# Spectral GNN plus LSTM kernel: first layer's chunk loop run in pairs over two buffer sets and two PSUM bank sets, and the Sturm pivot recurrence issued at full width

A Trainium2 kernel in raw Bass, reviewed for correctness before it was run.

## The reference

~~~python
import numpy as np
import jax
import jax.numpy as jnp
def _softmax(x, axis=-1):
    return jax.nn.softmax(x, axis=axis)
def _gelu(x):
    return jax.nn.gelu(x, approximate=True)
def _silu(x):
    return jax.nn.silu(x)
def _sigmoid(x):
    return jax.nn.sigmoid(x)
def _layernorm(x, axis=-1, eps=1e-05):
    m = jnp.mean(x, axis=axis, keepdims=True)
    v = jnp.var(x, axis=axis, keepdims=True)
    return (x - m) / jnp.sqrt(v + eps)
def _scatter_add(tgt, idx, src, axis=0):
    return tgt.at[idx].add(src)
def _segment_sum(src, seg, n):
    return jax.ops.segment_sum(src, seg, n)
kernel_name = 'mk_adj_resnorm_d2_adj_r2_095f83'
def setup_inputs(seed: int=0):
    np.random.seed(seed)
    _w = jnp.asarray
    def _rec_inputs():
        import jax
        import jax.numpy as jnp
        _gk = jax.random.key(seed)
        x = -0.0003929 + 0.9999 * jax.random.normal(jax.random.fold_in(_gk, 1), (32, 256, 128), jnp.float32)
        _w = (1.0 + jnp.arange(256, dtype=jnp.float32)) ** (-0.5)
        _w = _w / _w.mean()
        _pij = jnp.clip(0.015625 * _w[:, None] * _w[None, :], 0.0, 1.0)
        _a = jax.random.uniform(jax.random.fold_in(_gk, 2), (256, 256)) < _pij
        _a = jnp.logical_or(_a, jnp.swapaxes(_a, -1, -2))
        _a = jnp.logical_or(_a, jnp.eye(256, dtype=bool))
        _af = _a.astype(jnp.float32)
        _d = jnp.maximum(_af.sum(-1), 1.0) ** (-0.5)
        _af = _af * _d[..., :, None] * _d[..., None, :]
        adj = _af
        return (x, adj)
    x, adj = _rec_inputs()
    def _L0_gnn_setup():
        import jax, jax.numpy as jnp
        import numpy as np
        B, N, D_IN, HID, D_OUT = (64, 512, 128, 128, 128)
        key = jax.random.key(seed)
        kf, ka, kw1, kw2 = jax.random.split(key, 4)
        features = jax.random.normal(kf, (B, N, D_IN), dtype=jnp.float32)
        A = jax.random.uniform(ka, (N, N), dtype=jnp.float32)
        A = 0.5 * (A + A.T)
        lim1 = float(np.sqrt(6.0 / (D_IN + HID)))
        lim2 = float(np.sqrt(6.0 / (HID + D_OUT)))
        W1 = jax.random.uniform(kw1, (D_IN, HID), minval=-lim1, maxval=lim1, dtype=jnp.float32)
        b1 = jnp.zeros((HID,), jnp.float32)
        W2 = jax.random.uniform(kw2, (HID, D_OUT), minval=-lim2, maxval=lim2, dtype=jnp.float32)
        b2 = jnp.zeros((D_OUT,), jnp.float32)
        return {'features': features, 'A': A, 'W1': W1, 'b1': b1, 'W2': W2, 'b2': b2}
    _L0_gnn_all = _L0_gnn_setup()
    _L0_gnn_in = {k: v for k, v in _L0_gnn_all.items() if k in ('W1', 'b1', 'W2', 'b2')}
    del _L0_gnn_all
    def _L1_gnn_setup():
        import jax, jax.numpy as jnp
        import numpy as np
        B, T, D, H = (64, 1024, 128, 128)
        MAX_SKIP = 4
        def _lstm_last(Wih, Whh, bih, bhh, xs):
            N, _, Hd = xs.shape
            bias = bih + bhh
            def step(carry, x_t):
                h, c = carry
                g = x_t @ Wih.T + h @ Whh.T + bias
                i, f, gg, o = jnp.split(g, 4, axis=-1)
                c = jax.nn.sigmoid(f) * c + jax.nn.sigmoid(i) * jnp.tanh(gg)
                h = jax.nn.sigmoid(o) * jnp.tanh(c)
                return ((h, c), None)
            init = (jnp.zeros((N, Hd), xs.dtype), jnp.zeros((N, Hd), xs.dtype))
            (h_last, _), _ = jax.lax.scan(step, init, jnp.swapaxes(xs, 0, 1))
            return h_last
        key = jax.random.key(seed)
        ks = jax.random.split(key, 8)
        s = 0.05
        x = jax.random.normal(ks[0], (B, T, D), jnp.float32)
        adj = jax.random.uniform(ks[1], (T, T), jnp.float32) / T
        Wg0 = jax.random.normal(ks[2], (D, H), jnp.float32) * s
        bg0 = jnp.zeros((H,), jnp.float32)
        Wg1 = jax.random.normal(ks[3], (H, H), jnp.float32) * s
        bg1 = jnp.zeros((H,), jnp.float32)
        Wih = jax.random.normal(ks[4], (MAX_SKIP, 4 * H, H), jnp.float32) * s
        Whh = jax.random.normal(ks[5], (MAX_SKIP, 4 * H, H), jnp.float32) * s
        bih = jax.random.normal(ks[6], (MAX_SKIP, 4 * H), jnp.float32) * s
        bhh = jax.random.normal(ks[7], (MAX_SKIP, 4 * H), jnp.float32) * s
        return dict(x=x, adj=adj, Wg0=Wg0, bg0=bg0, Wg1=Wg1, bg1=bg1, Wih=Wih, Whh=Whh, bih=bih, bhh=bhh)
    _L1_gnn_all = _L1_gnn_setup()
    _L1_gnn_in = {k: v for k, v in _L1_gnn_all.items() if k in ('Wg0', 'bg0', 'Wg1', 'bg1', 'Wih', 'Whh', 'bih', 'bhh')}
    del _L1_gnn_all
    return {'x': x, 'adj': adj, 'L0_gnn_W1': _L0_gnn_in['W1'], 'L0_gnn_b1': _L0_gnn_in['b1'], 'L0_gnn_W2': _L0_gnn_in['W2'], 'L0_gnn_b2': _L0_gnn_in['b2'], 'L1_gnn_Wg0': _L1_gnn_in['Wg0'], 'L1_gnn_bg0': _L1_gnn_in['bg0'], 'L1_gnn_Wg1': _L1_gnn_in['Wg1'], 'L1_gnn_bg1': _L1_gnn_in['bg1'], 'L1_gnn_Wih': _L1_gnn_in['Wih'], 'L1_gnn_Whh': _L1_gnn_in['Whh'], 'L1_gnn_bih': _L1_gnn_in['bih'], 'L1_gnn_bhh': _L1_gnn_in['bhh']}
def reference(x, adj, L0_gnn_W1, L0_gnn_b1, L0_gnn_W2, L0_gnn_b2, L1_gnn_Wg0, L1_gnn_bg0, L1_gnn_Wg1, L1_gnn_bg1, L1_gnn_Wih, L1_gnn_Whh, L1_gnn_bih, L1_gnn_bhh):
    import jax
    import jax.numpy as jnp
    def _L0_gnn_ref(features, A, W1, b1, W2, b2):
        import jax, jax.numpy as jnp
        import numpy as np
        B, N, D_IN, HID, D_OUT = (64, 512, 128, 128, 128)
        deg = jnp.sum(A, axis=0) + jnp.sum(A, axis=1) - jnp.diagonal(A)
        d_inv_sqrt = jnp.where(deg > 0, jax.lax.rsqrt(deg), 0.0)
        L = jnp.diag(deg) - A
        L_norm = d_inv_sqrt[:, None] * L * d_inv_sqrt[None, :]
        _, U = jnp.linalg.eigh(L_norm)
        agg = jnp.einsum('mn,bnd->bmd', U.T, features)
        h = jax.nn.relu(agg @ W1 + b1)
        out = h @ W2 + b2
        return jnp.einsum('nm,bmd->bnd', U, out)
    def _L1_gnn_ref(x, adj, Wg0, bg0, Wg1, bg1, Wih, Whh, bih, bhh):
        import jax, jax.numpy as jnp
        import numpy as np
        B, T, D, H = (64, 1024, 128, 128)
        MAX_SKIP = 4
        def _lstm_last(Wih, Whh, bih, bhh, xs):
            N, _, Hd = xs.shape
            bias = bih + bhh
            def step(carry, x_t):
                h, c = carry
                g = x_t @ Wih.T + h @ Whh.T + bias
                i, f, gg, o = jnp.split(g, 4, axis=-1)
                c = jax.nn.sigmoid(f) * c + jax.nn.sigmoid(i) * jnp.tanh(gg)
                h = jax.nn.sigmoid(o) * jnp.tanh(c)
                return ((h, c), None)
            init = (jnp.zeros((N, Hd), xs.dtype), jnp.zeros((N, Hd), xs.dtype))
            (h_last, _), _ = jax.lax.scan(step, init, jnp.swapaxes(xs, 0, 1))
            return h_last
        h = jax.nn.relu(jnp.einsum('ts,bsh->bth', adj, x @ Wg0 + bg0))
        h = jax.nn.relu(jnp.einsum('ts,bsh->bth', adj, h @ Wg1 + bg1))
        Bv, Tv, Hd = h.shape
        for p in range(1, MAX_SKIP + 1):
            nw = Tv // p
            wins = h[:, :nw * p, :].reshape(Bv * nw, p, Hd)
            last = _lstm_last(Wih[p - 1], Whh[p - 1], bih[p - 1], bhh[p - 1], wins)
            idx = jnp.arange(nw) * p + (p - 1)
            h = h.at[:, idx, :].set(last.reshape(Bv, nw, Hd))
        return h
    x = _layernorm(x + _L0_gnn_ref(x, adj, L0_gnn_W1, L0_gnn_b1, L0_gnn_W2, L0_gnn_b2), axis=-1)
    x = _layernorm(x + _L1_gnn_ref(x, adj, L1_gnn_Wg0, L1_gnn_bg0, L1_gnn_Wg1, L1_gnn_bg1, L1_gnn_Wih, L1_gnn_Whh, L1_gnn_bih, L1_gnn_bhh), axis=-1)
    return x
_drawn_inputs = setup_inputs
def setup_inputs(seed=0):
    import zlib
    import numpy as np
    out = dict(_drawn_inputs(seed))
    spreads = {'L0_gnn_b1': (0.0, 0.1),
     'L0_gnn_b2': (0.0, 0.1),
     'L1_gnn_bg0': (0.0, 0.8),
     'L1_gnn_bg1': (0.0, 0.8)}
    factors = {'L1_gnn_Wg0': 8.0,
     'L1_gnn_Wg1': 8.0,
     'L1_gnn_Wih': 8.0,
     'L1_gnn_Whh': 8.0,
     'L1_gnn_bih': 2.849,
     'L1_gnn_bhh': 2.902}
    for name, (base, spread) in spreads.items():
        noise = np.random.default_rng([zlib.crc32(name.encode()), seed]).standard_normal(out[name].shape)
        drawn = base * np.exp(spread * noise) if base else spread * noise
        out[name] = jnp.asarray(drawn.astype(out[name].dtype))
    for name, factor in factors.items():
        out[name] = (out[name] * factor).astype(out[name].dtype)
    return out
~~~

## The kernel before

This version passed the check below.

Parts that the change does not touch are left out, as marked.

~~~python
from contextlib import ExitStack
import concourse.bass as bass
from concourse import mybir
ALU = mybir.AluOpType
ACT = mybir.ActivationFunctionType
F32 = mybir.dt.float32
AX_X = mybir.AxisListType.X
P = 128
T = 2
N = T * P
LN_EPS = 1e-5
TINY = 1e-30
POINTS = 7
ROUNDS = 6
BIG = 1e38
FLOOR = 1e-37
DEFLATE = 8.0 * 2.0 ** -24
class Chain:
    def __init__(self, engine, sem, base=0):
        self.engine, self.sem, self.base, self.n = engine, sem, base, 0
    def post(self, ins):
        self.n += 1
        ins.then_inc(self.sem, 1)
    def wait(self, n):
        self.engine.wait_ge(self.sem, self.base + n)
    def __call__(self, ins):
# ... lines 27 to 29 left out
def spectral_lstm_kernel(nc, x, adj, W1, b1, W2, b2, Wg0, bg0, Wg1, bg1, Wih, Whh, bih, bhh, out, DEBUG=None):
    B = x.shape[0]
    with ExitStack() as ctx:
        def sb(name, shape, dt=F32):
            return ctx.enter_context(nc.sbuf_tensor(name, shape, dt))
        def sem(name):
            return ctx.enter_context(nc.semaphore(name))
        banks = [ctx.enter_context(nc.psum_tensor(f"bank{i}", [P, 512], F32)) for i in range(8)]
        GR = 4
        H = P // 2
# ... lines 40 to 44 left out
        A = sb("A", [P, T, N + 1])
        I_vec = sb("I_vec", [P, T, N + 1])
        I_ = I_vec[:, :, 0:N]
# ... lines 48 to 52 left out
        QT = sb("QT", [P, T, N])
# ... lines 54 to 56 left out
        U = sb("U", [P, T, N])
        UT = sb("UT", [P, T, N])
        S = sb("S", [P, T, N])
# ... lines 60 to 71 left out
        NB = sb("NB", [P, N])
# ... lines 73 to 75 left out
        VP = [sb(f"VP{i}", [P, 4, T]) for i in range(2)]
# ... lines 77 to 86 left out
        F = GR * POINTS
        GRID = H * F
# ... lines 89 to 114 left out
        Z = sb("Z", [P, T, N])
        ZT = sb("ZT", [P, T, N])
# ... lines 117 to 126 left out
        D = P
        C = B // 8
        CHUNKS = B // C
        CW = C * D
        xs = sb("xs", [P, T, B * D])
        G = sb("G", [P, T, B * D])
# ... lines 133 to 139 left out
        WT = [sb("WihT", [P, 16, P]), sb("WhhT", [P, 16, P])]
        bstage = sb("bstage", [16, 2, P])
        bias = sb("bias", [P, 16])
        xst = sb("xst", [P, T, CW])
        xT = sb("xT", [P, T, CW])
        xw = sb("xw", [P, T, CW])
        Ub2 = sb("Ub2", [P, T, D])
        rsumU = sb("rsumU", [P, T])
        rl = sb("rl", [P, T, CW])
        urT = sb("urT", [P, C, N])
        st6 = sb("st6", [P, T * C, 6])
        mvc = sb("mvc", [P, T * C, 2])
        MV = sb("MV", [P, T, B, 2])
        rstd = sb("rstd", [P, T, B])
        rsq = sb("rsq", [P, T, B])
        spare = iter(G[:].rearrange("p t n -> p (t n)")[:, i * T * CW:(i + 1) * T * CW] for i in range(8))
        def tiles(flat):
            return flat.rearrange("p (t n) -> p t n", t=T)
        def sequences(flat):
            return flat.rearrange("p (c n) -> p c n", c=C)
        x1c = [xst, tiles(next(spare))]
        h1 = [rl, tiles(next(spare))]
        xws = [xw, tiles(next(spare))]
        axT = [urT, sequences(next(spare))]
        ahT = [sequences(next(spare)) for _ in range(2)]
        hc = [sequences(next(spare)) for _ in range(2)]
        dx_flat = dx[:].rearrange("p n f -> p (n f)")
        q_flat = q[:].rearrange("p n f -> p (n f)")
        gates, cell, prod, tcell = [], [], [], []
        for flat in (dx_flat, q_flat):
            gates.append(flat[:, 0:2048].rearrange("p (g c) -> p g c", g=4))
            for i, buf in enumerate((cell, prod, tcell)):
                buf.append(flat[:, 2048 + 512 * i:2560 + 512 * i])
        hid = [m[:].rearrange("p t n -> p (t n)") for m in (junk, qtmp)]
        JOBS = []
        for half in range(2):
            JOBS.append((1, 0, lambda h, half=half: h.rearrange("p c n -> p (c n)")[:, half * 512:(half + 1) * 512],
                         True, (512,)))
        for wd in (2, 3, 4):
            nw = N // wd
            for s_ in range(wd):
                JOBS.append((wd, s_, lambda h, s_=s_, wd=wd, nw=nw: h[:, :, s_:s_ + (nw - 1) * wd + 1:wd],
                             s_ == wd - 1, (C, nw)))
        NJ = len(JOBS)
        GATES = [3 if s_ == 0 else 4 for _, s_, _, _, _ in JOBS]
        NG = sum(GATES)
        PAIRS = CHUNKS // 2
        def jobs_before(i, k, s):
            return i * 2 * NJ + 2 * k + s
        def acts_before(i, k, s):
            return i * 2 * NG + 2 * sum(GATES[:k]) + s * GATES[k]
        def prods_before(i, k, s):
            later = [2 if step else 0 for _, step, _, _, _ in JOBS]
            return i * 2 * sum(later) + 2 * sum(later[:k]) + s * later[k]
        def shaped(flat, shape):
            n = 1
# ... lines 196 to 257 left out
        ZT_ready = sem("ZT_ready")
        ZT_saved = sem("ZT_saved")
        Uraw_ready = sem("Uraw_ready")
        Uraw_saved = sem("Uraw_saved")
        gram_ready = sem("gram_ready")
        gram_saved = sem("gram_saved")
        U_ready = sem("U_ready")
        U_saved = sem("U_saved")
        stored = sem("stored")
        PHASES = [(k * 64, (k + 1) * 64, k * 64) for k in range(4)]
        HH = (24, 21)
        def hh_before(j, t0):
            return j * HH[0] if t0 == 0 else j * HH[1] + P * (HH[0] - HH[1])
        def qtmp_before(j, t0):
            return j * 2 if t0 == 0 else j + P
        MS_FIRST = 4 * (P - 1) + 10
        MS_LINKS = MS_FIRST + 3
        QC = P // 4
        def pivots_done(i):
            return 2 + 4 * i
        CONSTS = 8 + POINTS
        block = ctx.enter_context(nc.Block())
        @block.sync
        def _(sp):
            sp.dma_start(adj_sb[:], adj.rearrange("(t p) n -> p t n", p=P)).then_inc(loaded_adj, 16)
            for dst, src in ((W1s, W1), (W2s, W2), (Wg0s, Wg0), (Wg1s, Wg1)):
                sp.dma_start(dst[:], src).then_inc(w_loaded, 16)
            sp.dma_start(b1_bc[:], b1.partition_broadcast(P)).then_inc(w_loaded, 16)
            sp.dma_start(b2_bc[:], b2.partition_broadcast(P)).then_inc(w_loaded, 16)
            for k in range(C):
                sp.dma_start(bg0_row[:, k, :], bg0.unsqueeze(0)).then_inc(w_loaded, 16)
            sp.dma_start(bg1_row[:], bg1.unsqueeze(0)).then_inc(w_loaded, 16)
            for w_, (src, bsrc) in enumerate(((Wih, bih), (Whh, bhh))):
                sp.dma_start(wstage[w_].rearrange("p (k d) -> p k d", k=16),
                             src.rearrange("w (g r) d -> r (w g) d", r=P)).then_inc(gw_loaded, 16)
                sp.dma_start(bstage[:, w_, :], bsrc.rearrange("w (g r) -> (w g) r", r=P)).then_inc(gw_loaded, 16)
            for t in range(T):
                sp.dma_start(xs[:, t, :].rearrange("p (b d) -> p b d", b=B),
                             x[:, t * P:(t + 1) * P, :].rearrange("b p d -> p b d")).then_inc(x_loaded, 16)
            if not DEBUG:
                with sp.Fori(0, CHUNKS) as c:
                    sp.wait_ge(out_ready, (c + 1) * T * C)
                    for t in range(T):
                        sp.dma_start(out[bass.ds(c * C, C), t * P:(t + 1) * P, :].rearrange("b p d -> p b d"),
                                     xs[:, t, bass.ds(c * CW, CW)].rearrange("p (b d) -> p b d", b=C)
                                     ).then_inc(stored, 16)
                sp.wait_ge(stored, 16 * T * CHUNKS)
            if DEBUG:
                sp.wait_ge(U_saved, 2)
# ... lines 307 to 379 left out
        def _(act):
            act.wait_ge(consts, CONSTS)
            for k in range(8):
                act.wait_ge(wT_ready, k + 1)
                nc.scalar.activation(WT[k // 4][:, k % 4 * 4:k % 4 * 4 + 4, :].rearrange("p k d -> p (k d)"),
                                     banks[4 + k % 4][:, :], ACT.Copy).then_inc(wT_saved, 1)
            act.wait_ge(rsum_ready, 2)
            nc.scalar.activation(bias[:], banks[3][:, 256:272], ACT.Copy).then_inc(rsum_saved, 1)
            for k in range(2):
                nc.scalar.activation(rsum_row[:, k, :], banks[3][0:1, 0:N], ACT.Copy).then_inc(rsum_saved, 1)
            act.wait_ge(deg_ready, 1)
            nc.scalar.activation(rowC[:], rowB[:], ACT.Sqrt).then_inc(degroot_ready, 1)
            for j0, j1, c0 in PHASES:
                t0 = c0 // P
                with act.Fori(j0 // 2, j1 // 2) as half_j:
                    for odd in range(2):
                        n = act.snap(half_j * 2 + (odd + 1))
# ... lines 397 to 400 left out
                        for src, dst in ((A, col_A), (I_vec, col_I), (below, col_below)):
                            nc.scalar.activation(dst[:, t0:T], src[:, t0:T, bass.ds(j + 1, 1)].squeeze(2),
                                                 ACT.Copy).then_inc(cols_ready, 1)
                        act.wait_ge(nrv_ready, n)
                        act.wait_ge(qrow_ready, act.snap(half_j * 2 + (odd + 2)))
                        act.wait_ge(QT_done, qtmp_before(j, t0) + 1)
                        for t in range(t0, T):
                            nc.scalar.activation(qtmp[:, t, :], banks[5][:, 0:N], ACT.Copy,
                                                 scale=parts_of[1 - odd][:, 0, t:t + 1]).then_inc(qtmp_ready, 1)
            act.wait_ge(x_loaded, 16 * T)
            with act.Fori(0, CHUNKS) as c:
                for t in range(T):
                    nc.scalar.activation(xst[:, t, :], xs[:, t, bass.ds(c * CW, CW)], ACT.Copy).then_inc(xst_ready, 1)
                for t in range(T):
                    act.wait_ge(xT_ready, c * T + t + 1)
                    nc.scalar.activation(xT[:, t, :], banks[1 + t][:, :], ACT.Copy).then_inc(xT_saved, 1)
                for t in range(T):
                    act.wait_ge(G_ready, c * T + t + 1)
                    nc.scalar.activation(G[:, t, bass.ds(c * CW, CW)], banks[3 + t][:, :],
                                         ACT.Copy).then_inc(G_saved, 1)
            act.wait_ge(Znorm_ready, 1)
            nc.scalar.activation(zr[:, 0:2], nsq[:], ACT.Sqrt).then_inc(Zroot_ready, 1)
            with act.Fori(0, CHUNKS) as c:
                for t in range(T):
                    act.wait_ge(aggb_ready, 1 + c * T + t + 1)
                    nc.scalar.activation(rl[:, t, :], rl[:, t, :], ACT.Relu).then_inc(relu_ready, 1)
                for t in range(T):
                    act.wait_ge(ur_ready, c * T + t + 1)
                    nc.scalar.activation(urT[:, 2 * t:2 * t + 2, :].rearrange("p c n -> p (c n)"),
                                         banks[2 + t][:, :], ACT.Copy).then_inc(ur_saved, 1)
            act.wait_ge(x1_stats, 1)
            nc.scalar.activation(rsq[:], MV[:, :, :, 1], ACT.Sqrt, bias=eps_col[:, 0:1]).then_inc(x1_root, 1)
            with act.Fori(0, PAIRS) as i:
                for s in range(2):
                    if s == 0:
                        act.wait_ge(x1c_ready, (i + 1) * 2 * T * C)
                    for t in range(T):
                        nc.scalar.activation(x1c[s][:, t, :], xs[:, t, bass.ds(i * (2 * CW) + s * CW, CW)],
                                             ACT.Copy).then_inc(x1s_ready, 1)
                for s in range(2):
                    for t in range(T):
                        act.wait_ge(ax_ready, (i * 2 + s) * T + t + 1)
                        nc.scalar.activation(axT[s][:, 2 * t:2 * t + 2, :].rearrange("p c n -> p (c n)"),
                                             banks[4 * s + 2 + t][:, :], ACT.Copy).then_inc(ax_saved, 1)
                for s in range(2):
                    for t in range(T):
                        act.wait_ge(h1_ready, (i * 2 + s) * T + t + 1)
                        nc.scalar.activation(h1[s][:, t, :], banks[4 * s + t][:, :], ACT.Relu).then_inc(h1_saved, 1)
                for s in range(2):
                    for t in range(T):
                        act.wait_ge(ah_ready, (i * 2 + s) * T + t + 1)
                        nc.scalar.activation(ahT[s][:, 2 * t:2 * t + 2, :].rearrange("p c n -> p (c n)"),
                                             banks[4 * s + 2 + t][:, :], ACT.Copy).then_inc(ah_saved, 1)
                for s in range(2):
                    for t in range(T):
                        act.wait_ge(h2_ready, (i * 2 + s) * T + t + 1)
                        nc.scalar.activation(hc[s][:, 2 * t:2 * t + 2, :].rearrange("p c n -> p (c n)"),
                                             banks[4 * s + t][:, :], ACT.Relu).then_inc(h2_saved, 1)
                for k, (wd, step, _, _, shape) in enumerate(JOBS):
                    for s in range(2):
# ... lines 461 to 476 left out
        def _(pe):
# ... lines 478 to 509 left out
            ins.then_inc(rsum_ready, 1)
            nc.tensor.transpose(banks[3][:, 256:272], bstage[:, 0, :], ident[0:16, 0:16]).then_inc(rsum_ready, 1)
            pe.wait_ge(rsum_saved, 3)
            for j0, j1, c0 in PHASES:
# ... lines 514 to 534 left out
            with pe.Fori(0, CHUNKS) as c:
# ... lines 536 to 541 left out
                for t in range(T):
# ... lines 543 to 548 left out
                    ins.then_inc(G_ready, 1)
            pe.wait_ge(G_saved, 1 + CHUNKS * T)
            def search_products(n):
                pe.wait_ge(last_ready, n)
                nc.tensor.matmul(banks[6][:, 0:F], swap[:], last[:], start=True, stop=True).then_inc(partner_ready, 1)
                pe.wait_ge(count_ready, n)
                nc.tensor.matmul(banks[7][:, 0:F], pair[:], cnt[:], start=True, stop=True).then_inc(total_ready, 1)
            search_products(1)
            pe.wait_ge(spread_ready, 1)
            for k in range(4):
                nc.tensor.matmul(banks[k][:, 0:GRID // 4], ones[:],
                                 spread_cnt[:, k * (H // 4):(k + 1) * (H // 4), :].rearrange("p h f -> p (h f)"),
                                 start=True, stop=True).then_inc(allcnt_ready, 1)
            with pe.Fori(0, ROUNDS - 1) as r:
                search_products(pe.snap(r + 2))
            pe.wait_ge(q_ready, 1)
            for k in range(2):
                nc.tensor.matmul(banks[6 + k][:, :], swap[:], q4[:, k * 512:(k + 1) * 512], start=True,
                                 stop=True).then_inc(qswap_ready, 1)
            pe.wait_ge(amax_ready, 2)
            nc.tensor.matmul(banks[0][:, 0:2], ones[:], pv[:, 0:2], start=True, stop=True).then_inc(alam_ready, 1)
            pe.wait_ge(Z_ready, T)
            for t in range(T):
                for s in range(T):
                    ins = nc.tensor.transpose(banks[t][:, s * P:(s + 1) * P], Z[:, s, t * P:(t + 1) * P], ident[:])
                ins.then_inc(ZT_ready, 1)
            pe.wait_ge(ZT_saved, 2)
            def square(bank, lhsT, rhs):
                for m in range(T):
                    for k in range(T):
                        ins = nc.tensor.matmul(banks[bank][:, m * N:(m + 1) * N], lhsT[:, k, m * P:(m + 1) * P],
                                               rhs[:, k, :], start=(k == 0), stop=(k == T - 1))
                return ins
            square(2, QT, ZT).then_inc(Uraw_ready, 1)
            square(3, ZT, QT).then_inc(Uraw_ready, 1)
            pe.wait_ge(Uraw_saved, 2)
            square(4, U, U).then_inc(gram_ready, 1)
            pe.wait_ge(gram_saved, 1)
            square(5, UT, Xp).then_inc(U_ready, 1)
            square(6, Xp, UT).then_inc(U_ready, 1)
            pe.wait_ge(U_saved, 2)
            with pe.Fori(0, CHUNKS) as c:
                pe.wait_ge(aggb_ready, 1 + c * T)
                for m in range(T):
                    for k in range(T):
                        ins = nc.tensor.matmul(banks[m][:, :], U[:, k, m * P:(m + 1) * P],
                                               G[:, k, bass.ds(c * CW, CW)], start=(k == 0), stop=(k == T - 1))
                    ins.then_inc(agg_ready, 1)
                pe.wait_ge(relu_ready, (c + 1) * T)
                for b in range(C):
                    o = banks[2 + b // 2][:, b % 2 * N:(b % 2 + 1) * N]
                    for k in range(T):
                        ins = nc.tensor.matmul(o, rl[:, k, b * P:(b + 1) * P], UT[:, k, :], start=(k == 0),
                                               stop=(k == T - 1))
                    if b % 2:
                        ins.then_inc(ur_ready, 1)
                pe.wait_ge(ur_saved, (c + 1) * T)
                pe.wait_ge(y_used, 1 + c * T)
                for t in range(T):
                    for b in range(C):
                        ins = nc.tensor.matmul(banks[4 + t][:, b * P:(b + 1) * P], urT[:, b, t * P:(t + 1) * P],
                                               W2s[:], start=True, stop=True)
                    ins.then_inc(y_ready, 1)
            def gate_products(k, s, which, rhs, start, stop):
                wd, step, _, _, shape = JOBS[k]
                for g_ in (0, 2, 1, 3):
                    if g_ == 1 and step == 0:
                        continue
                    ins = nc.tensor.matmul(shaped(banks[4 * s + g_][:, :], shape),
                                           WT[which][:, 4 * (wd - 1) + g_, :], rhs, start=start, stop=stop)
                return ins
            def times_adj(src, s, done):
                for b in range(C):
                    o = banks[4 * s + 2 + b // 2][:, b % 2 * N:(b % 2 + 1) * N]
                    for k in range(T):
                        ins = nc.tensor.matmul(o, src[:, k, b * P:(b + 1) * P], adjT[:, k, :], start=(k == 0),
                                               stop=(k == T - 1))
                    if b % 2:
                        ins.then_inc(done, 1)
            with pe.Fori(0, PAIRS) as i:
                for s in range(2):
                    pe.wait_ge(x1s_ready, (i * 2 + s + 1) * T)
                    times_adj(x1c[s], s, ax_ready)
                for s in range(2):
                    pe.wait_ge(ax_saved, (i * 2 + s + 1) * T)
                    pe.wait_ge(x2_ready, 1 + i * (2 * T))
                    for t in range(T):
                        nc.tensor.matmul(banks[4 * s + t][:, :], rsum_row[:, 0, t * P:(t + 1) * P],
                                         bg0_row[:].rearrange("o c d -> o (c d)"), start=True, stop=False,
                                         skip_group_check=True)
                        for b in range(C):
                            ins = nc.tensor.matmul(banks[4 * s + t][:, b * P:(b + 1) * P],
                                                   axT[s][:, b, t * P:(t + 1) * P], Wg0s[:], start=False,
                                                   stop=(b == C - 1), skip_group_check=True)
# ... lines 643 to 646 left out
                for s in range(2):
                    pe.wait_ge(ah_saved, (i * 2 + s + 1) * T)
                    for t in range(T):
                        nc.tensor.matmul(banks[4 * s + t][:, :], bg1_row[:], rsum_row[:].rearrange("o c n -> o (c n)"),
                                         start=True, stop=False)
                        nc.tensor.matmul(banks[4 * s + t][:, :], Wg1s[:],
                                         ahT[s][:, 2 * t:2 * t + 2, :].rearrange("p c n -> p (c n)"),
                                         start=False, stop=True).then_inc(h2_ready, 1)
                for k, (wd, step, seq, _, shape) in enumerate(JOBS):
                    for s in range(2):
# ... lines 657 to 675 left out
        def _(dve):
            V = nc.vector
# ... lines 678 to 716 left out
            for j0, j1, c0 in PHASES:
                t0, w = c0 // P, N - c0
                ts = slice(t0, T)
                with dve.Fori(j0 // 2, j1 // 2) as half_j:
                    for odd in range(2):
# ... lines 722 to 737 left out
                        times_column(t0)
                        hh.wait(1)
                        hh.post(V.tensor_scalar(sgh[:], a_lead, 0.0, -0.5, ALU.is_ge, ALU.add))
                        at_sgh = hh.n
                        dve.wait_ge(root_ready, n)
                        hh.post(V.reciprocal(sm[:, 0:1], root))
                        hh.wait(at_sgh)
                        hh.post(V.tensor_scalar(signed_sr[:], sr[:], sgh[:, 0:1], None, ALU.mult))
                        at_signed = hh.n
                        if t0 == 0:
                            times_column(1)
                        hh.wait(at_signed)
                        hh.post(V.scalar_tensor_tensor(out=nb, in0=sm[:, 0:1], scalar=signed_sr[:, 0:1],
                                                       in1=signed_sr[:, 1:2], op0=ALU.mult, op1=ALU.add))
                        at_nb = hh.n
                        hh.post(V.tensor_scalar(flag[:], sigma, TINY, None, ALU.is_gt))
                        dve.wait_ge(cols_ready, 3 * n)
                        hh.wait(at_nb)
                        V.scalar_tensor_tensor(out=vec_col[:, ts], in0=col_I[:, ts], scalar=nb, in1=vec_col[:, ts],
                                               op0=ALU.mult, op1=ALU.add).then_inc(v_ready, 1)
# ... lines 758 to 764 left out
                        V.tensor_scalar(vp[:, 0, ts], vec_col[:, ts], 1.0, None, ALU.mult).then_inc(v_kept, 1)
                        hh.wait(at_h)
                        hh.post(V.reciprocal(sm[:, 3:4], sm[:, 2:3]))
                        at_rh = hh.n
# ... lines 769 to 771 left out
                        hh.post(V.tensor_tensor(vp[:, 2:4, ts], vp[:, 0:2, ts],
                                                col_below[:, ts].unsqueeze(1).to_broadcast([P, 2, T - t0]), ALU.mult))
                        hh.wait(at_rh)
                        hh.post(V.tensor_scalar(sm[:, 4:5], sm[:, 3:4], flag[:, 0:1], -1.0, ALU.mult, ALU.mult))
                        at_minus = hh.n
                        hh.post(V.tensor_tensor(base_col[:, ts], col_A[:, ts], col_below[:, ts], ALU.mult))
                        minus_rh = sm[:, 4:5]
                        dve.wait_ge(qtmp_ready, 1 + qtmp_before(j, t0))
                        hh.wait(at_minus)
                        V.tensor_scalar(parts[:, :, ts], vp[:, :, ts], minus_rh, None, ALU.mult).then_inc(nrv_ready, 1)
                        hh.post(V.tensor_scalar(sm[:, 6:7], v_lead, minus_rh, None, ALU.mult))
# ... lines 783 to 786 left out
                        at_lead = hh.n
                        hh.wait(at_lead - 2)
                        dve.wait_ge(prow_ready, n)
                        hh.post(V.tensor_scalar(sm[:, 7:8], prow[:, w:w + 1], sm[:, 6:7], prow[:, lead], ALU.mult,
# ... lines 791 to 793 left out
                        at_g = hh.n
                        hh.wait(at_k)
                        V.scalar_tensor_tensor(out=vec_col[:, ts], in0=parts[:, 2, ts], scalar=sm[:, 7:8],
                                               in1=base_col[:, ts], op0=ALU.mult, op1=ALU.add).then_inc(a_ready, 1)
                        hh.post(V.tensor_scalar(NB[:, bass.ds(j, 1)], nb, 1.0, None, ALU.mult))
                        hh.wait(at_g)
                        hh.post(V.scalar_tensor_tensor(out=s2[:, ts], in0=parts[:, 0, ts], scalar=sm[:, 5:6],
                                                       in1=parts[:, 1, ts], op0=ALU.mult, op1=ALU.add))
# ... lines 802 to 806 left out
                        for t in range(t0, T):
                            hh.wait(first + 1 + t - t0)
                            ins = V.scalar_tensor_tensor(out=A[:, t, c0:N], in0=arow[:, 0:w],
                                                         scalar=s2[:, t:t + 1], in1=A[:, t, c0:N],
# ... lines 811 to 838 left out
                                        op0=ALU.mult, op1=ALU.add))
            for g in range(GR):
                link(V.tensor_scalar(lo[:, g:g + 1], sm[:, 4:5], 1.0, None, ALU.mult))
            link(V.tensor_tensor_scan(out=steps_row[:], data0=ones[:, 0:F], data1=ones[:, 0:F], initial=0.0,
                                      op0=ALU.add, op1=ALU.bypass))
            link(V.tensor_scalar(sm[:, 0:1], eigidx[:, 0:1], float(F), None, ALU.mult))
            link(V.tensor_scalar(steps_row[:], steps_row[:], sm[:, 0:1], 1.0 / (GRID + 1), ALU.add, ALU.mult))
            link(V.memset(dd[:, 0:1], 0.0))
            link(V.memset(e2d[:, 0:1], 0.0))
            link(V.tensor_copy(dd[0:H, :], d_row[0:H, :]))
            link(V.tensor_copy(dd[H:P, :], d_row[H:P, ::-1]))
            link(V.tensor_copy(e2d[0:H, 1:N], e2s[0:H, 1:N]))
            link(V.tensor_copy(e2d[H:P, 1:N], e2s[H:P, N - 1:0:-1]))
            V.tensor_scalar(pts[:], steps_row[:], width[:, 0:1], lo[:, 0:1], ALU.mult, ALU.add).then_inc(pts_ready, 1)
            def pivots(chain, steps, shifted, pivot, width_, quarter=None):
                halves = (slice(0, width_ // 2), slice(width_ // 2, width_))
                for i in range(1, steps):
                    if quarter and i % QC == 0:
                        quarter(i // QC)
                    for s in halves:
                        if i > 1:
                            chain.wait(chain.n - 1)
                        chain.post(V.reciprocal(inv[:, s], pivot(i - 1)[:, s]))
                    for s in halves:
                        chain.wait(chain.n - 1)
                        chain.post(V.scalar_tensor_tensor(out=pivot(i)[:, s], in0=inv[:, s], scalar=e2d[:, i:i + 1],
                                                          in1=shifted(i)[:, s], op0=ALU.mult, op1=ALU.add))
                chain.wait(chain.n)
            def count_below(ms, n, cells):
                dve.wait_ge(pts_ready, n)
                ms(V.tensor_tensor(dx[:, 0:QC, :], dd[:, 0:QC].unsqueeze(2).to_broadcast([P, QC, F]),
                                   pts[:].unsqueeze(1).to_broadcast([P, QC, F]), ALU.subtract))
                ms(V.tensor_copy(q[:, 0, :], dx[:, 0, :]))
                pivots(ms, P, lambda i: dx[:, i, :], lambda i: q[:, i, :], F,
                       lambda c: dve.wait_ge(dx_ready, 3 * (n - 1) + c))
                V.tensor_scalar(last[:], q[:, P - 1, :], -BIG, BIG, ALU.max, ALU.min).then_inc(last_ready, 1)
                dve.wait_ge(last_ready, n)
                ms.post(V.tensor_scalar(q[:, 3 * QC:P, :], q[:, 3 * QC:P, :], 0.0, None, ALU.is_lt))
                ms.post(V.tensor_scalar(gneg[:], last[:], 0.0, None, ALU.is_lt))
                ms.wait(ms.n - 1)
                dve.wait_ge(negative_ready, n)
                ms(V.tensor_reduce(cnt[:], q[:, 2 * QC:P, :].rearrange("p n f -> p f n"), AX_X, ALU.add))
                dve.wait_ge(partner_ready, n)
                ms(V.reciprocal(inv[:], banks[6][:, 0:F]))
                ms(V.scalar_tensor_tensor(out=inv[:], in0=inv[:], scalar=e2s[:, P:P + 1], in1=last[:],
                                          op0=ALU.mult, op1=ALU.add))
                ms(V.tensor_scalar(inv[:], inv[:], 0.0, None, ALU.is_lt))
                ms(V.tensor_tensor(inv[:], inv[:], gneg[:], ALU.subtract))
                V.scalar_tensor_tensor(out=cnt[:], in0=inv[:], scalar=lower_half[:, 0:1], in1=cnt[:],
                                       op0=ALU.mult, op1=ALU.add).then_inc(count_ready, 1)
                ms(V.tensor_scalar(width[:], width[:], 1.0 / cells, None, ALU.mult))
                dve.wait_ge(total_ready, n)
            def step_up(ms):
                ms(V.scalar_tensor_tensor(out=lo[:], in0=moved[:], scalar=width[:, 0:1], in1=lo[:],
                                          op0=ALU.mult, op1=ALU.add))
            ms = Chain(dve, ms_link)
            count_below(ms, 1, GRID + 1)
            assert ms.n == MS_FIRST, ms.n
# ... lines 897 to 981 left out
            K = N // 16 - 1
# ... lines 983 to 1044 left out
            V.scalar_tensor_tensor(out=Xp[:].rearrange("p t n -> p (t n)"), in0=banks[4][:, :], scalar=-0.5,
                                   in1=wk[:].rearrange("p t n -> p (t n)"), op0=ALU.mult,
                                   op1=ALU.add).then_inc(gram_saved, 1)
            for i, dst in enumerate((U, UT)):
                dve.wait_ge(U_ready, i + 1)
                V.tensor_copy(dst[:].rearrange("p t n -> p (t n)"), banks[5 + i][:, :]).then_inc(U_saved, 1)
            net = Chain(dve, net_link)
            dve.wait_ge(U_saved, 2)
            dve.wait_ge(w_loaded, 16 * (7 + C))
            for t in range(T):
                net(V.tensor_reduce(rsumU[:, t:t + 1], U[:, t, :], AX_X, ALU.add))
                net(V.tensor_scalar(Ub2[:, t, :], b2_bc[:], rsumU[:, t:t + 1], None, ALU.mult))
            before = net.n
            def stats(chain, c, xw=xw):
                for t in range(T):
                    for b in range(C):
                        V.bn_stats(st6[:, t * C + b, :], xw[:, t, b * D:(b + 1) * D]).then_inc(chain.sem, 1)
                        chain.n += 1
                dve.wait_ge(chain.sem, chain.base + chain.n)
                for t in range(T):
                    V.tensor_scalar(xs[:, t, bass.ds(c * CW, CW)], xw[:, t, :], 1.0, None,
                                    ALU.mult).then_inc(chain.sem, 1)
                for i in range(T * C):
                    V.bn_aggr(mvc[:, i, :], st6[:, i, :]).then_inc(chain.sem, 1)
                chain.n += T + T * C
                dve.wait_ge(chain.sem, chain.base + chain.n)
                chain(V.tensor_scalar(MV[:, :, bass.ds(c * C, C), :].rearrange("p t c k -> p t (c k)"),
                                      mvc[:].rearrange("p (t c) k -> p t (c k)", t=T), 1.0, None, ALU.mult))
            def over_batches(tile):
                return tile.unsqueeze(1).to_broadcast([P, C, D])
            STATS = 2 * T * C + T + 1
            with dve.Fori(0, CHUNKS) as c:
                net = Chain(dve, net_link, before + c * (T + STATS))
                for t in range(T):
                    dve.wait_ge(agg_ready, c * T + t + 1)
                    V.tensor_tensor(rl[:, t, :].rearrange("p (c d) -> p c d", c=C),
                                    banks[t][:, :].rearrange("p (c d) -> p c d", c=C), over_batches(b1_bc[:]),
                                    ALU.add).then_inc(aggb_ready, 1)
                for t in range(T):
                    dve.wait_ge(y_ready, c * T + t + 1)
                    here = xs[:, t, bass.ds(c * CW, CW)]
                    V.tensor_tensor(xw[:, t, :], here, banks[4 + t][:, :], ALU.add).then_inc(y_used, 1)
                    dve.wait_ge(y_used, 1 + c * T + t + 1)
                    here = xw[:, t, :].rearrange("p (c d) -> p c d", c=C)
                    net(V.tensor_tensor(here, here, over_batches(Ub2[:, t, :]), ALU.add))
                stats(net, c)
            V.tensor_copy(sm[:, 0:1], sm[:, 1:2]).then_inc(x1_stats, 1)
            dve.wait_ge(x1_root, 1)
            fin = Chain(dve, fin_link)
            fin(V.reciprocal(rstd[:], rsq[:]))
            with dve.Fori(0, CHUNKS) as c:
                for t in range(T):
                    for b in range(C):
                        here = xs[:, t, bass.ds(c * CW + b * D, D)]
                        V.tensor_scalar(here, here, MV[:, t, bass.ds(c * C + b, 1), 0],
                                        rstd[:, t, bass.ds(c * C + b, 1)], ALU.subtract,
                                        ALU.mult).then_inc(x1c_ready, 1)
            dve.wait_ge(x1c_ready, T * B)
            with dve.Fori(0, PAIRS) as i:
                for k, (wd, step, seq, kept, shape) in enumerate(JOBS):
                    for s in range(2):
# ... lines 1106 to 1131 left out
            dve.wait_ge(x2_root, 1)
            V.reciprocal(rstd[:], rsq[:]).then_inc(x2_stats, 1)
            dve.wait_ge(x2_stats, 2)
            with dve.Fori(0, CHUNKS) as c:
# ... lines 1136 to 1141 left out
_INS = ['x', 'adj', 'L0_gnn_W1', 'L0_gnn_b1', 'L0_gnn_W2', 'L0_gnn_b2', 'L1_gnn_Wg0', 'L1_gnn_bg0', 'L1_gnn_Wg1',
        'L1_gnn_bg1', 'L1_gnn_Wih', 'L1_gnn_Whh', 'L1_gnn_bih', 'L1_gnn_bhh']
def kernel(**inputs):
# ... lines 1145 to 1150 left out
    for name in _INS:
        a = _np.ascontiguousarray(inputs[name])
        arrays[f"in_{name}_dram"] = a
        args.append(nc.dram_tensor(f"in_{name}_dram", a.shape, _mybir.dt.from_np(a.dtype), kind="ExternalInput").ap())
    args.append(nc.dram_tensor("out_0_dram", inputs['x'].shape, F32, kind="ExternalOutput").ap())
# ... lines 1156 to 1159 left out
~~~

## The change

The first graph layer now handles two batch chunks per trip, so that TensorE, ScalarE and VectorE can work on one chunk while the other waits. The second set of working tiles (`rls[1]`, `urTs[1]`, `xw1[1]`) is cut from `dx`, which is idle between the last pivot recurrence and the LSTM. Chunk `s` uses PSUM banks `4*s` to `4*s+3`, with the `W2` product reusing the banks of the product before it. The pivot recurrence drops its split into two halves and issues one reciprocal and one fused multiply-add per step; the link counts that other engines wait on are adjusted to match.

~~~diff
--- before.py
+++ after.py
@@ -164,8 +164,11 @@
         ahT = [sequences(next(spare)) for _ in range(2)]
         hc = [sequences(next(spare)) for _ in range(2)]
         dx_flat = dx[:].rearrange("p n f -> p (n f)")
         q_flat = q[:].rearrange("p n f -> p (n f)")
+        rls = [rl, tiles(dx_flat[:, 0:1024])]
+        urTs = [urT, sequences(dx_flat[:, 1024:2048])]
+        xw1 = [xw, tiles(dx_flat[:, 2048:3072])]
         gates, cell, prod, tcell = [], [], [], []
         for flat in (dx_flat, q_flat):
             gates.append(flat[:, 0:2048].rearrange("p (g c) -> p g c", g=4))
             for i, buf in enumerate((cell, prod, tcell)):
@@ -269,13 +272,13 @@
         def hh_before(j, t0):
             return j * HH[0] if t0 == 0 else j * HH[1] + P * (HH[0] - HH[1])
         def qtmp_before(j, t0):
             return j * 2 if t0 == 0 else j + P
-        MS_FIRST = 4 * (P - 1) + 10
+        MS_FIRST = 2 * (P - 1) + 10
         MS_LINKS = MS_FIRST + 3
         QC = P // 4
         def pivots_done(i):
-            return 2 + 4 * i
+            return 2 + 2 * i
         CONSTS = 8 + POINTS
         block = ctx.enter_context(nc.Block())
         @block.sync
         def _(sp):
@@ -419,16 +422,18 @@
                     nc.scalar.activation(G[:, t, bass.ds(c * CW, CW)], banks[3 + t][:, :],
                                          ACT.Copy).then_inc(G_saved, 1)
             act.wait_ge(Znorm_ready, 1)
             nc.scalar.activation(zr[:, 0:2], nsq[:], ACT.Sqrt).then_inc(Zroot_ready, 1)
-            with act.Fori(0, CHUNKS) as c:
-                for t in range(T):
-                    act.wait_ge(aggb_ready, 1 + c * T + t + 1)
-                    nc.scalar.activation(rl[:, t, :], rl[:, t, :], ACT.Relu).then_inc(relu_ready, 1)
-                for t in range(T):
-                    act.wait_ge(ur_ready, c * T + t + 1)
-                    nc.scalar.activation(urT[:, 2 * t:2 * t + 2, :].rearrange("p c n -> p (c n)"),
-                                         banks[2 + t][:, :], ACT.Copy).then_inc(ur_saved, 1)
+            with act.Fori(0, PAIRS) as i:
+                for s in range(2):
+                    for t in range(T):
+                        act.wait_ge(aggb_ready, 1 + (i * 2 + s) * T + t + 1)
+                        nc.scalar.activation(rls[s][:, t, :], rls[s][:, t, :], ACT.Relu).then_inc(relu_ready, 1)
+                for s in range(2):
+                    for t in range(T):
+                        act.wait_ge(ur_ready, (i * 2 + s) * T + t + 1)
+                        nc.scalar.activation(urTs[s][:, 2 * t:2 * t + 2, :].rearrange("p c n -> p (c n)"),
+                                             banks[4 * s + 2 + t][:, :], ACT.Copy).then_inc(ur_saved, 1)
             act.wait_ge(x1_stats, 1)
             nc.scalar.activation(rsq[:], MV[:, :, :, 1], ACT.Sqrt, bias=eps_col[:, 0:1]).then_inc(x1_root, 1)
             with act.Fori(0, PAIRS) as i:
                 for s in range(2):
@@ -586,30 +591,34 @@
             pe.wait_ge(gram_saved, 1)
             square(5, UT, Xp).then_inc(U_ready, 1)
             square(6, Xp, UT).then_inc(U_ready, 1)
             pe.wait_ge(U_saved, 2)
-            with pe.Fori(0, CHUNKS) as c:
-                pe.wait_ge(aggb_ready, 1 + c * T)
-                for m in range(T):
-                    for k in range(T):
-                        ins = nc.tensor.matmul(banks[m][:, :], U[:, k, m * P:(m + 1) * P],
-                                               G[:, k, bass.ds(c * CW, CW)], start=(k == 0), stop=(k == T - 1))
-                    ins.then_inc(agg_ready, 1)
-                pe.wait_ge(relu_ready, (c + 1) * T)
-                for b in range(C):
-                    o = banks[2 + b // 2][:, b % 2 * N:(b % 2 + 1) * N]
-                    for k in range(T):
-                        ins = nc.tensor.matmul(o, rl[:, k, b * P:(b + 1) * P], UT[:, k, :], start=(k == 0),
-                                               stop=(k == T - 1))
-                    if b % 2:
-                        ins.then_inc(ur_ready, 1)
-                pe.wait_ge(ur_saved, (c + 1) * T)
-                pe.wait_ge(y_used, 1 + c * T)
-                for t in range(T):
+            with pe.Fori(0, PAIRS) as i:
+                pe.wait_ge(aggb_ready, 1 + i * (2 * T))
+                for s in range(2):
+                    for m in range(T):
+                        for k in range(T):
+                            ins = nc.tensor.matmul(banks[4 * s + m][:, :], U[:, k, m * P:(m + 1) * P],
+                                                   G[:, k, bass.ds(i * (2 * CW) + s * CW, CW)], start=(k == 0),
+                                                   stop=(k == T - 1))
+                        ins.then_inc(agg_ready, 1)
+                pe.wait_ge(y_used, 1 + i * (2 * T))
+                for s in range(2):
+                    pe.wait_ge(relu_ready, (i * 2 + s + 1) * T)
                     for b in range(C):
-                        ins = nc.tensor.matmul(banks[4 + t][:, b * P:(b + 1) * P], urT[:, b, t * P:(t + 1) * P],
-                                               W2s[:], start=True, stop=True)
-                    ins.then_inc(y_ready, 1)
+                        o = banks[4 * s + 2 + b // 2][:, b % 2 * N:(b % 2 + 1) * N]
+                        for k in range(T):
+                            ins = nc.tensor.matmul(o, rls[s][:, k, b * P:(b + 1) * P], UT[:, k, :], start=(k == 0),
+                                                   stop=(k == T - 1))
+                        if b % 2:
+                            ins.then_inc(ur_ready, 1)
+                for s in range(2):
+                    pe.wait_ge(ur_saved, (i * 2 + s + 1) * T)
+                    for t in range(T):
+                        for b in range(C):
+                            ins = nc.tensor.matmul(banks[4 * s + 2 + t][:, b * P:(b + 1) * P],
+                                                   urTs[s][:, b, t * P:(t + 1) * P], W2s[:], start=True, stop=True)
+                        ins.then_inc(y_ready, 1)
             def gate_products(k, s, which, rhs, start, stop):
                 wd, step, _, _, shape = JOBS[k]
                 for g_ in (0, 2, 1, 3):
                     if g_ == 1 and step == 0:
@@ -850,21 +859,14 @@
             link(V.tensor_copy(e2d[0:H, 1:N], e2s[0:H, 1:N]))
             link(V.tensor_copy(e2d[H:P, 1:N], e2s[H:P, N - 1:0:-1]))
             V.tensor_scalar(pts[:], steps_row[:], width[:, 0:1], lo[:, 0:1], ALU.mult, ALU.add).then_inc(pts_ready, 1)
             def pivots(chain, steps, shifted, pivot, width_, quarter=None):
-                halves = (slice(0, width_ // 2), slice(width_ // 2, width_))
                 for i in range(1, steps):
                     if quarter and i % QC == 0:
                         quarter(i // QC)
-                    for s in halves:
-                        if i > 1:
-                            chain.wait(chain.n - 1)
-                        chain.post(V.reciprocal(inv[:, s], pivot(i - 1)[:, s]))
-                    for s in halves:
-                        chain.wait(chain.n - 1)
-                        chain.post(V.scalar_tensor_tensor(out=pivot(i)[:, s], in0=inv[:, s], scalar=e2d[:, i:i + 1],
-                                                          in1=shifted(i)[:, s], op0=ALU.mult, op1=ALU.add))
-                chain.wait(chain.n)
+                    chain(V.reciprocal(inv[:, 0:width_], pivot(i - 1)))
+                    chain(V.scalar_tensor_tensor(out=pivot(i), in0=inv[:, 0:width_], scalar=e2d[:, i:i + 1],
+                                                 in1=shifted(i), op0=ALU.mult, op1=ALU.add))
             def count_below(ms, n, cells):
                 dve.wait_ge(pts_ready, n)
                 ms(V.tensor_tensor(dx[:, 0:QC, :], dd[:, 0:QC].unsqueeze(2).to_broadcast([P, QC, F]),
                                    pts[:].unsqueeze(1).to_broadcast([P, QC, F]), ALU.subtract))
@@ -1072,23 +1074,25 @@
                                       mvc[:].rearrange("p (t c) k -> p t (c k)", t=T), 1.0, None, ALU.mult))
             def over_batches(tile):
                 return tile.unsqueeze(1).to_broadcast([P, C, D])
             STATS = 2 * T * C + T + 1
-            with dve.Fori(0, CHUNKS) as c:
-                net = Chain(dve, net_link, before + c * (T + STATS))
-                for t in range(T):
-                    dve.wait_ge(agg_ready, c * T + t + 1)
-                    V.tensor_tensor(rl[:, t, :].rearrange("p (c d) -> p c d", c=C),
-                                    banks[t][:, :].rearrange("p (c d) -> p c d", c=C), over_batches(b1_bc[:]),
-                                    ALU.add).then_inc(aggb_ready, 1)
-                for t in range(T):
-                    dve.wait_ge(y_ready, c * T + t + 1)
-                    here = xs[:, t, bass.ds(c * CW, CW)]
-                    V.tensor_tensor(xw[:, t, :], here, banks[4 + t][:, :], ALU.add).then_inc(y_used, 1)
-                    dve.wait_ge(y_used, 1 + c * T + t + 1)
-                    here = xw[:, t, :].rearrange("p (c d) -> p c d", c=C)
-                    net(V.tensor_tensor(here, here, over_batches(Ub2[:, t, :]), ALU.add))
-                stats(net, c)
+            with dve.Fori(0, PAIRS) as i:
+                for s in range(2):
+                    for t in range(T):
+                        dve.wait_ge(agg_ready, (i * 2 + s) * T + t + 1)
+                        V.tensor_tensor(rls[s][:, t, :].rearrange("p (c d) -> p c d", c=C),
+                                        banks[4 * s + t][:, :].rearrange("p (c d) -> p c d", c=C),
+                                        over_batches(b1_bc[:]), ALU.add).then_inc(aggb_ready, 1)
+                for s in range(2):
+                    net = Chain(dve, net_link, before + (i * 2 + s) * (T + STATS))
+                    for t in range(T):
+                        dve.wait_ge(y_ready, (i * 2 + s) * T + t + 1)
+                        here = xs[:, t, bass.ds(i * (2 * CW) + s * CW, CW)]
+                        V.tensor_tensor(xw1[s][:, t, :], here, banks[4 * s + 2 + t][:, :], ALU.add).then_inc(y_used, 1)
+                        dve.wait_ge(y_used, 1 + (i * 2 + s) * T + t + 1)
+                        here = xw1[s][:, t, :].rearrange("p (c d) -> p c d", c=C)
+                        net(V.tensor_tensor(here, here, over_batches(Ub2[:, t, :]), ALU.add))
+                    stats(net, i * 2 + s, xw1[s])
             V.tensor_copy(sm[:, 0:1], sm[:, 1:2]).then_inc(x1_stats, 1)
             dve.wait_ge(x1_root, 1)
             fin = Chain(dve, fin_link)
             fin(V.reciprocal(rstd[:], rsq[:]))
~~~

## The check

The check is the build for the chip, then a run in the instruction-level simulator with its race detector on. The run must end, and the outputs must be finite and agree with the reference within bounds. The ways it can end:

A. it passes
B. a data race: two accesses to the same memory (SBUF, PSUM or DRAM) that nothing orders, a PSUM bank conflict among them
C. a semaphore race: a wait that different increments can meet, or an increment or clear that is not ordered with a wait and can change what the wait sees
D. deadlock or hang: instructions wait on each other for ever, whether the build finds the cycle, the simulator stops, or the run times out
E. NaN or inf turns up in an output or on the way
F. wrong values: finite, but they differ from the reference by more than the check allows
G. a read of memory that was never written or still holds another tile's data, or an access out of bounds
H. the build refuses the kernel: no space, an operand or instruction that the hardware rules do not allow, or a check of the builder such as low-precision accumulation
I. the chip stops the program with an error

## The review, before the run

**Sizes.** B = 32 gives C = 4, CW = 512, CHUNKS = 8 and PAIRS = 4. `dx` holds 128·28 = 3584 columns. The three new views take 0:1024, 1024:2048 and 2048:3072, each 2·512 or 4·256 columns, so they are disjoint and in bounds.

**Reuse of `dx`.**
- Earlier users include the eigenvalue search. Pool's `dx` quarters are consumed behind `dx_ready`, and the Z, U and `U_saved` steps come before the first write to `rls[1]`.
- Later users are `gates`, `cell`, `prod` and `tcell`. They start only after `x1_stats`, `x1c_ready` and `x1s_ready`, and VectorE posts `x1_stats` after consuming every `y_ready`.
- `G` is still read by the `agg` products, so taking the second set from `dx` and not from `spare` is right.

**Banks 0, 1, 4, 5 (`agg`).**
- PE waits `aggb_ready >= 1 + i * (2 * T)`, which is 1, 5, 9, 13. VectorE posts four per trip on top of the initial one, so all four earlier reads are complete.
- On trip 0, banks 4 and 5 are free through `gram_saved` and `U_saved`.

**Banks 2, 3, 6, 7 (`ur`, then `y`).**
- Before `ur`, `pe.wait_ge(y_used, 1 + i * (2 * T))` covers all four `y` reads of the previous trip.
- Before `y` overwrites `ur`, `pe.wait_ge(ur_saved, (i * 2 + s + 1) * T)` covers both ScalarE reads of that `s`.
- ScalarE may still be reading banks 6 and 7 while PE writes 2 and 3; those are different banks.
- Each accumulation group closes before the next `start` in its bank.

**SBUF tiles across trips.**
- `rls[s]`: VectorE rewrites it after the previous trip's last `y_ready`, which PE posts after all the `ur` products that read it. PE reads it only after `relu_ready`.
- `urTs[s]`: ScalarE rewrites it after this trip's `ur_ready`, which follows last trip's `y` products on PE.
- `xw1[s]`, `st6`, `mvc`: `stats` waits on its chain before each is used again.

**Counts.** In order (s, t), `relu_ready`, `ur_ready`, `ur_saved`, `agg_ready` and `y_ready` each gain four per trip, and every wait is `(i*2+s)*T + t + 1` or `(i*2+s+1)*T`. The `net` base steps by T + STATS = 2 + 19 = 21 per chunk, against 2 adds, 8 `bn_stats`, 2 copies, 8 `bn_aggr` and 1 store, which is also 21. The total over 8 chunks is unchanged.

**Deadlock.** PE issues all four `agg` groups before it waits on `y_used`, whose value comes from the previous trip. ScalarE does all four relus before any `ur` copy, and PE needs only the relus of `s` for `ur` of `s`. There is no cycle.

**Indices.** The largest `MV` slice starts at (3·2+1)·4 = 28 and ends at 32. The largest `xs` slice ends at 4096 = B·D.

**Pivots.**
- Each step is now two links, each waited on through `chain(...)`, which is stricter than before.
- `count_below` posts 2 + 2·127 + 8 = 264, equal to `2 * (P - 1) + 10`. The assert on `MS_FIRST` checks this at build.
- Pivot i is complete at `2 + 2 * i`, matching `pivots_done`. Pool can flag a quarter once the next pivot exists, because its reciprocal has then been read.
- The arithmetic per element is the same, so values do not move.

**Least trusted place.** The left-out callers of `pivots` and of `pivots_done` deserve the least trust. The second call (apparently GR wide, into `q4`) must return exactly `width_` columns, because `inv[:, 0:width_]` now meets an unsliced `pivot(i)`. No left-out wait may rely on the old four links per step. The named constants were all updated and Python-side counts follow by themselves, so only a hidden literal or offset would break it. A hidden access to `dx` during the first layer is the other unseen risk.

Chances: A 0.85, B 0.05, C 0.02, D 0.03, E 0.005, F 0.02, G 0.01, H 0.01, I 0.005.

Forecast: A

## The result

The version passed the check.

## Which parts matter

Each of these was run through the same check:

- the change without its part at lines 277 to 430 (from `return 2 + 4 * i`) of the kernel before: deadlocked ("DeadlockException: Deadlock detected! / simulate(): machine quiescent with 31 timeline(s) still parked — deadlock: /   core 0 I-1141: parked on DeviceAcquire { device: Engine { engine: PE, component: WAIT_STAGE }, role: OTHER, parts: DeviceParts { mask: 65535, mode: 0 } }")
- the change without its part at lines 590 to 611 (from `with pe.Fori(0, CHUNKS) as c:`) of the kernel before: deadlocked ("DeadlockException: Deadlock detected! / simulate(): machine quiescent with 7 timeline(s) still parked — deadlock: /   core 0 I-1254: parked on SemWait { wait: SyncWait { sync_type: semaphore, id: 119, ant_name: Some("ur_saved"), wait_mode: sem_ge_reg, wait_value: None, wait_reg: Some("PE_tmp_1242") }, receive_overhead_ns: 12 }")

## Why

The version passes. Two new schemes have to agree across engines: the order of work in a paired trip, and the link counts of the shorter pivot recurrence. A run with a part left out bears on each.

**Order of work within a trip.** VectorE adds the bias for both chunks before it touches any `y`. ScalarE does the relus of both chunks before any `ur` copy. So PE must issue all four `agg` groups before it waits for this trip's `ur` copies or `y` adds. The new PE loop does this: the `agg` loop over `s` and `m` stands first, and `pe.wait_ge(ur_saved, (i * 2 + s + 1) * T)` comes after both chunks' `ur` products.

The run that kept the old PE loop shows the slip. In its first trip the old loop posts `agg_ready` to 2, passes `pe.wait_ge(relu_ready, (c + 1) * T)` at 2, writes `ur`, then waits for `ur_saved` at 2. Its next `agg` products stand behind that wait.
- ScalarE, in code order, must finish the relus of `s = 1` before its `ur` copies. It waits for `aggb_ready` at 1 + 2 + 0 + 1 = 4.
- VectorE has brought `aggb_ready` to 3 and waits for `agg_ready` at 3, which only PE's next trip posts.

PE waits for ScalarE, ScalarE for VectorE and VectorE for PE. The tool names `ur_saved` on a wait register called `PE_tmp_1242`, which fits.

**Pivot links.** `count_below` posts one link for `dx` and one for `q[:, 0, :]`, then two per step, so pivot i is complete at `2 + 2 * i`. The whole of the first call makes 2 + 254 + 8 = 264, which is `MS_FIRST`.

The other run restored both `return 2 + 4 * i` and the old ScalarE loop, and it deadlocked. VectorE reaches `dve.wait_ge(negative_ready, n)` in the first search with 2 + 254 + 2 = 258 links posted. The old formula asks 258 for pivot 64 and 382 for pivot 95. A wait on a pivot past 64 therefore cannot be met while VectorE stands there.

The waiter and the post of `negative_ready` are in left-out lines, so this step is inferred. The tool line names only PE at `WAIT_STAGE` and no semaphore. By count, the old ScalarE loop alone would not hang: it gives two relus, two copies, then two relus again, all reachable. It would leave `rls[1]` without its relu (not run alone).

**PSUM banks.** `y` overwrites the `ur` banks only after `ur_saved` reaches that chunk's count. Dropping that wait would let PE write a bank that ScalarE reads (not run). The next trip's `ur` is held by `y_used`, and also through `relu_ready`: VectorE posts the `aggb_ready` increments of a trip only after it has waited out every `y_used` of the previous trip.

**SBUF views.** `rls[1]`, `urTs[1]` and `xw1[1]` take columns 0 to 3072 of the 3584 in `dx` and do not overlap. PE reads `rls[s]` before the same trip's `y` products, and VectorE rewrites it only after the next trip's `agg_ready`. Cutting them from `G` instead would put them over data that the `agg` products still read (not run).

**VectorE chain.** The `net` base advances 21 per chunk, equal to the 2 + 8 + 2 + 8 + 1 posts.

The evidence does not settle whether the change is faster, how close the values come to the bound, or which of the two restored pieces stopped the first run.

## On a chip

No run on a chip is shown. The PSUM page of the Trainium skill says that two engines on one bank and quadrant at the same time raise an error and can corrupt data, so the new reuse of banks 2, 3, 6 and 7 rests on `ur_saved`, `y_used` and `relu_ready` holding there as they did in the simulator. Whether the pairing saves time on the chip rests on nothing shown.

## The review in hindsight

The forecast of A was right. Two steps decided it. The first was the deadlock paragraph: "PE issues all four `agg` groups before it waits on `y_used`", together with ScalarE doing "all four relus before any `ur` copy". The run with the old PE loop shows that issuing all four groups before the wait on `ur_saved`, more than before the one on `y_used`, is what keeps the three engines moving: there PE stops on `ur_saved` with only two `agg` groups issued.

The second was the link count, 2 + 2·127 + 8 = 264, and the match with `pivots_done`. The review also named a left-out wait relying on the old four links per step as a remaining risk. The run that restored `2 + 4 * i` (with the old ScalarE loop) did hang, which fits that concern, while the full change passed.

The review credits `y_used` with protecting the `ur` banks between trips. That is correct, though `relu_ready` already implies it, so that wait is less critical than it reads. No real flaw stands in the argument.

## What to carry to other kernels

When a loop is regrouped to handle two chunks per trip, walk the engines together through the first trip with real semaphore values: if two engines now do both chunks of a stage before the next stage, the engine that feeds them must issue both chunks before its first wait on their later work. Regrouping ScalarE and VectorE but not TensorE deadlocked here. When a chain posts fewer increments per step, every formula that turns a step into a count must change with it, and an assert on the total helps for the part it covers.
